# A change to a kernel

A Trainium2 kernel in Tile for eight cores. Each change is traced through the code before it is run; then its result is given, and at the end why.

## The inputs

From the reference program:

~~~python
kernel_name = 'mk_conv_seq_d1_conv_nhwc768_a1ea62'
~~~

The reference program's inputs, by name, type and shape, before any split over the cores:

~~~text
x: bfloat16 [1, 48, 48, 768]
L0_conv_qkv_w: bfloat16 [768, 2304]
L0_conv_qkv_b: bfloat16 [2304]
L0_conv_proj_w: bfloat16 [768, 768]
L0_conv_proj_b: bfloat16 [768]
L0_conv_rel_pos_h: bfloat16 [95, 64]
L0_conv_rel_pos_w: bfloat16 [95, 64]
L0_conv_ln1_g: bfloat16 [768]
L0_conv_ln1_b: bfloat16 [768]
L0_conv_ln2_g: bfloat16 [768]
L0_conv_ln2_b: bfloat16 [768]
L0_conv_mlp_w1: bfloat16 [768, 3072]
L0_conv_mlp_b1: bfloat16 [3072]
L0_conv_mlp_w2: bfloat16 [3072, 768]
L0_conv_mlp_b2: bfloat16 [768]
~~~

## The kernel

This version passes the check below.

~~~python
from contextlib import ExitStack
import numpy as np
import ml_dtypes
import concourse.bass as bass
from concourse import mybir
BF = mybir.dt.bfloat16
F32 = mybir.dt.float32
AF = mybir.ActivationFunctionType
ALU = mybir.AluOpType
AX = mybir.AxisListType
P = 128
TOK = 288
NH = 12
C = 768
HID = 3072
NB = 96
SAFE = 70.0
GROUPS = [list(range(8))]
def input_shard_spec():
    return {"x": (None, ("core_a", "core_b", "hbm"), None, None)}
def _onehot():
    o = np.zeros((64, 18, 8, 16), np.float32)
    for t in range(18):
        for r in range(8):
            h = 6 * r + t // 3
            o[47 - h, t, r, :] = 1.0
    for j in range(16):
        o[48 + 15 - j, :, :, j] = 1.0
    return o.reshape(64, 18 * 128).astype(ml_dtypes.bfloat16)
def kernel(tc, ins, outs):
    nc = tc.nc
    I = {k.replace("L0_conv_", ""): v[(slice(None),) * len(v.shape)] for k, v in ins.items()}
    out_d = outs[0][:, :, :, :].flatten().rearrange("(n c) -> n c", c=C)
    x_d = I["x"].flatten().rearrange("(a p c) -> p a c", a=3, p=NB)
    oneh_d = nc.inline_tensor(_onehot(), name="onehot_keys")
    iden_d = nc.inline_tensor(np.eye(128, dtype=ml_dtypes.bfloat16), name="identity_bf16")
    st = ExitStack()
    cst = st.enter_context(tc.sbuf_pool(name="cst", bufs=1))
    print("sbuf remaining", nc.sbuf_bytes_remaining)
    ident = cst.tile([P, P], BF, name="ident")
    vecT = cst.tile([P, 72], F32, name="vecT")
    vecU = cst.tile([P, 42], F32, name="vecU")
    negh = cst.tile([P, 1], F32, name="negh")
    projw = cst.tile([P, 6, C], BF, name="projw")
    w1 = cst.tile([P, 6, HID], BF, name="w1")
    xb = cst.tile([NB, 3, C], F32, name="xb")
    attnT = cst.tile([P, 6, TOK], BF, name="attnT")
    elp = st.enter_context(tc.sbuf_pool(name="elp", bufs=1))
    offs = [0]
    def early(shape, name, dt=BF):
        n = int(np.prod(shape[1:])) * mybir.dt.size(dt)
        n = (n + 31) // 32 * 32
        t = elp.tile(shape, dt, name=name, offset=offs[0])
        offs[0] += n
        return t
    wqkv = early([P, 3, 3, 6, 256], "wqkv")
    xnT = early([P, 6, TOK], "xnT")
    kst = early([P, 6, TOK], "kst")
    xoff = offs[0]
    xsb = early([NB, 3, C], "xsb")
    pbb = early([NB, C], "pbb")
    vecr = early([30, P], "vecr")
    vecs = early([42, P], "vecs")
    relr = early([P, 2, 64], "relr")
    w2 = elp.tile([P, 24, C], BF, name="w2", offset=0)
    pleft1 = elp.tile([P, 18, 4, 32], BF, name="pleft1", offset=xoff)
    qh = elp.tile([P, 3, TOK], BF, name="qh", offset=36864)
    vh = elp.tile([P, 18, 65], BF, name="vh", offset=36864 + 1728)
    ats = ExitStack()
    atp = ats.enter_context(tc.sbuf_pool(name="atp", bufs=1))
    relT = atp.tile([P, 2, 192], BF, name="relT")
    qaug = atp.tile([P, NH, 3, TOK], BF, name="qaug")
    kaugs = atp.tile([P, 2, 18, P], BF, name="kaugs")
    kaug = [kaugs[:, i] for i in range(2)]
    kgs = atp.tile([P, 6, 8, TOK], BF, name="kgs")
    vst = [atp.tile([P, 3, 260], BF, name=f"vst{i}") for i in range(3)]
    vgs = atp.tile([P, 3, 18, 260], BF, name="vgs")
    attn = atp.tile([P, 2, C], BF, name="attn")
    attn3 = atp.tile([P, C], BF, name="attn3")
    pleft = [atp.tile([P, 18, 4, 32], BF, name="pleft"), pleft1]
    wk = ats.enter_context(tc.sbuf_pool(name="wkA", bufs=2))
    nc.vector.memset(w1[:, 0, 0:512], 0.0)
    nc.vector.memset(relT[:], 0.0)
    nc.vector.memset(qaug[64:128, :, 0, :], 0.0)
    for a in (0, 1, 2):
        (nc.scalar if a == 1 else nc.sync).dma_start(out=xsb[:, a, :], in_=x_d[:, a, :])
    nc.scalar.preload_act_table(AF.Exp)
    nc.sync.dma_start(out=ident[:], in_=iden_d[:, :])
    wq_d = I["qkv_w"].rearrange("(k p) n -> p k n", p=P)
    def load_w(g, s):
        return nc.sync.dma_start(out=wqkv[:, g, s], in_=wq_d[:, :, s * C + g * 256:s * C + g * 256 + 256])
    load_w(0, 1)
    pid = nc.gpsimd.partition_id()
    rows = [("ln1_g", 18, 6), ("ln1_b", 24, 6), ("qkv_b", 0, 18), ("ln2_g", 30, 6), ("ln2_b", 36, 6),
            ("mlp_b2", 42, 6), ("mlp_b1", 48, 24)]
    for n, r0, k in rows[:3]:
        nc.scalar.dma_start(out=vecr[r0:r0 + k, :], in_=I[n].rearrange("(r c) -> r c", c=P))
    nc.gpsimd.memset(relr[:], 0.0)
    nc.gpsimd.memset(negh[:], -0.5)
    nc.gpsimd.dma_start(out=relr[0:53, 0, :], in_=I["rel_pos_h"][bass.ds(pid * 6, 53), :])
    nc.gpsimd.dma_start(out=relr[0:95, 1, :], in_=I["rel_pos_w"][:, :])
    load_w(0, 0)
    load_w(0, 2)
    for i in range(2):
        nc.sync.dma_start(out=kaug[i][64:128], in_=oneh_d[:, :].rearrange("p (t c) -> p t c", c=P))
    nc.sync.dma_start(out=pbb[:], in_=I["proj_b"].partition_broadcast(NB))
    for w_ in (1, 0, 2):
        load_w(1, w_)
    for n, r0, k in rows[3:]:
        nc.sync.dma_start(out=vecs[r0 - 30:r0 - 30 + k, :], in_=I[n].rearrange("(r c) -> r c", c=P))
    def after(dma, ins_):
        tc.add_manual_dep(dma.ins, ins_.ins.name, mybir.DependencyInfo(mybir.DependencyClass.Sync, mybir.DependencyReason.DATA),
                          reason="load later")
    EN = mybir.EngineType
    ms = ExitStack()
    ms.enter_context(tc.manual_schedule(engines={EN.PE, EN.DVE, EN.Activation}))
    ps = ExitStack()
    psS = ps.enter_context(tc.psum_pool(name="psS", bufs=2))
    psV = ps.enter_context(tc.psum_pool(name="psV", bufs=2))
    psM = ps.enter_context(tc.psum_pool(name="psM", bufs=2))
    qn = [0]
    def bank(dt=F32):
        qn[0] += 1
        cols = 512 if dt == F32 else 1024
        if qn[0] % 2:
            return psM.tile([P, cols], dt, name="mm", tag="mm")
        return psV.tile([P, cols], dt, name="pv", tag="pv")
    wide = [True]
    def mmtile(dt=F32, cols=512):
        if wide[0]:
            return bank(dt)
        return psM.tile([P, cols], dt, name="mm", tag="mm")
    def layernorm_stats(src):
        stt = wk.tile([NB, 2, 6], F32, name="stt", tag="stt", bufs=3)
        mv = wk.tile([NB, 2], F32, name="mv", tag="mv", bufs=3)
        rstd = wk.tile([NB, 1], F32, name="rstd", tag="rstd", bufs=3)
        for i in range(2):
            nc.vector.bn_stats(stt[:, i, :], src[:, i * 384:(i + 1) * 384])
        nc.vector.bn_aggr(mv[:], stt[:].rearrange("p a b -> p (a b)"))
        nc.vector.tensor_scalar(mv[:, 1:2], mv[:, 1:2], 1e-5, None, ALU.add)
        nc.gpsimd.tensor_tensor(rstd[:], mv[:, 1:2], negh[0:NB], ALU.pow)
        return mv, rstd
    def layernorm_apply(src, st_, y=None):
        if y is None:
            y = wk.tile([NB, C], BF, name="lny", tag="lny", bufs=3)
        nc.vector.tensor_scalar(y[:], src, st_[0][:, 0:1], st_[1][:], ALU.subtract, ALU.mult)
        return y
    def warm(n, cols=512):
        pw = psM.tile([P, 512], F32, name="mm", tag="mm")
        for _ in range(n):
            nc.tensor.matmul(pw[:, 0:cols], w1[:, 0, 0:P], w1[:, 0, 0:cols], start=True, stop=True)
    warm(72, 64)
    warm(32, 128)
    xp = [psS.tile([P, 1024], F32, name="s", tag="s") for _ in range(2)]
    xpb = [t[:].bitcast(BF) for t in xp]
    def xslot(m):
        o = {0: 0, 1: TOK, 2: 2 * TOK, 3: 1024, 4: 0, 5: TOK}[m]
        return xpb[m // 4][:, o:o + TOK]
    junk = projw[0:NB, 3, :]
    sm = wk.tile([NB, 4], F32, name="sm")
    mv2 = wk.tile([NB, 2], F32, name="mv", tag="mv", bufs=3)
    rs2 = wk.tile([NB, 1], F32, name="rstd", tag="rstd", bufs=3)
    nc.scalar.activation(junk, xsb[:, 2, :], AF.Identity, accum_out=sm[:, 0:1])
    nc.scalar.activation(junk, xsb[:, 2, :], AF.Square, accum_out=sm[:, 1:2])
    lns = [layernorm_stats(xsb[:, a, :]) for a in range(2)]
    nc.vector.tensor_scalar(mv2[:, 0:1], sm[:, 0:1], 1.0 / C, None, ALU.mult)
    nc.vector.tensor_scalar(sm[:, 2:3], sm[:, 1:2], 1.0 / C, 1e-5, ALU.mult, ALU.add)
    ys = [layernorm_apply(xsb[:, 0, :], lns[0], projw[0:NB, 0, :])]
    nc.vector.scalar_tensor_tensor(sm[:, 3:4], mv2[:, 0:1], mv2[:, 0:1], sm[:, 2:3], ALU.mult, ALU.subtract)
    nc.vector.tensor_scalar(mv2[:, 1:2], sm[:, 3:4], -1.0, 1e-5, ALU.mult, ALU.max)
    nc.gpsimd.tensor_tensor(rs2[:], mv2[:, 1:2], negh[0:NB], ALU.pow)
    lns.append((mv2, rs2))
    ys += [layernorm_apply(xsb[:, a, :], lns[a], projw[0:NB, a, :]) for a in (1, 2)]
    for a in range(3):
        for m in range(6):
            nc.tensor.transpose(xslot(m)[:, a * NB:(a + 1) * NB], ys[a][:, m * P:(m + 1) * P], ident[0:NB, 0:NB])
        if a == 1:
            pt0 = mmtile(BF, 1024)
            nc.tensor.transpose(pt0[:, 0:30], vecr[:], ident[0:30, 0:30])
            nc.vector.tensor_copy(vecT[:, 0:30], pt0[:, 0:30])
    pt = mmtile(BF, 1024)
    for i in range(2):
        nc.tensor.transpose(pt[0:64, i * P:(i + 1) * P], relr[:, i, :], ident[:])
    for m in (0, 4, 1, 5, 2, 3):
        if m < 4:
            nc.vector.tensor_scalar(xnT[:, m, :], xslot(m), vecT[:, 18 + m:19 + m], vecT[:, 24 + m:25 + m], ALU.mult, ALU.add)
        else:
            nc.scalar.activation(xnT[:, m, :], xslot(m), AF.Identity, bias=vecT[:, 24 + m:25 + m], scale=vecT[:, 18 + m:19 + m])
    for i in range(2):
        nc.scalar.copy(relT[0:64, i, 64 - 64 * i:192 - 64 * i], pt[0:64, i * P:(i + 1) * P])
    for g in range(3):
        nc.gpsimd.memset(vst[g][:].rearrange("p a (h c) -> p a h c", c=65)[:, :, :, 64:65], 1.0)
    zsel = wk.tile([P, 2], BF, name="zsel", bufs=1)
    sst = wk.tile([P, 4], F32, name="sst", bufs=1)
    kall = wk.tile([P, 8], F32, name="kall", bufs=1)
    flag = wk.tile([1, 1], mybir.dt.int32, name="flag", bufs=1)
    sstb = wk.tile([P, 4], BF, name="sstb", bufs=1)
    smx = wk.tile([4, 1], BF, name="smx", bufs=1)
    mx = wk.tile([1, 4], F32, name="mx", bufs=1)
    ones = wk.tile([1, P], BF, name="ones", bufs=1)
    rjunk = wk.tile([P, 64], BF, name="rjunk", bufs=1)
    half = wk.tile([P, 4], F32, name="half", bufs=1)
    nc.gpsimd.memset(zsel[:], 0.0)
    nc.gpsimd.memset(zsel[0:64, 0:1], 1.0)
    nc.gpsimd.memset(zsel[64:128, 1:2], 1.0)
    nc.gpsimd.memset(sst[:], 0.0)
    nc.gpsimd.memset(ones[:], 1.0)
    nc.gpsimd.memset(half[:], 0.5)
    sq = wqkv[:, 0].rearrange("p a b c -> p (a b c)")[:, 0:12 * TOK].rearrange("p (s m t) -> p s m t", s=2, t=TOK)
    def square(g, n):
        if n < 2:
            q2 = qaug[0:64, 4 * g + n:4 * g + n + 3:2, 0, :]
            nc.vector.tensor_tensor(sq[64 * n:64 * n + 64, 0, 2 * g:2 * g + 2, :], q2, q2, ALU.mult)
        else:
            k2 = kst[:, 2 * g:2 * g + 2, :]
            nc.vector.tensor_tensor(sq[:, 1, 2 * g:2 * g + 2, :], k2, k2, ALU.mult)
    def table_norm(i_):
        nc.scalar.activation(rjunk[:], relr[:, i_, :], AF.Square, accum_out=sst[:, 2 + i_:3 + i_])
    nmx = wk.tile([P, 6], F32, name="nmx", bufs=1)
    def norm_mm(s_, j0):
        pn = mmtile()
        for j in range(2):
            for b, q0 in enumerate((0, 128, 160)):
                o = j * 6 + b * 2
                nc.tensor.matmul(pn[:, o:o + 2], sq[:, s_, j0 + j, q0:q0 + P], zsel[:], start=True, stop=True)
        nc.vector.tensor_reduce(nmx[:, 3 * s_ + j0 // 2:3 * s_ + j0 // 2 + 1], pn[:, 0:12], AX.X, ALU.max)
    def norms():
        nc.vector.tensor_reduce(sst[:, 0:2], nmx[:].rearrange("p (s c) -> p s c", s=2), AX.X, ALU.max)
        kx = wk.tile([P, 1], F32, name="kx", bufs=1)
        nc.gpsimd.tensor_copy(kx[:], sst[:, 1:2])
        n = cc.remote_dma_broadcast_einops(kall[:], kx[:], remote_sem=cc.sems[7], repeat="R p f -> S p (R f)")
        cc.wait_inc(cc.sems[7], n, acquire=[kall[:]])
    def norm_max1():
        nc.vector.tensor_reduce(sst[:, 1:2], kall[:], AX.X, ALU.max)
        nc.vector.tensor_copy(sstb[:], sst[:])
    def norm_max2():
        pt = mmtile(BF, 1024)
        nc.tensor.transpose(pt[0:4, 0:P], sstb[:], ident[:])
        nc.vector.tensor_reduce(smx[:], pt[0:4, 0:P], AX.X, ALU.max)
    def norm_max3():
        pt = mmtile(BF, 1024)
        nc.tensor.transpose(pt[0:1, 0:4], smx[:], ident[0:4, 0:4])
        nc.vector.tensor_copy(mx[:], pt[0:1, 0:4])
        nc.gpsimd.tensor_tensor(mx[:], mx[:], half[0:1], ALU.pow)
        nc.gpsimd.tensor_tensor(mx[:, 1:2], mx[:, 1:2], mx[:, 2:3], ALU.add)
        nc.gpsimd.tensor_tensor(mx[:, 1:2], mx[:, 1:2], mx[:, 3:4], ALU.add)
        nc.gpsimd.tensor_tensor(mx[:, 0:1], mx[:, 0:1], mx[:, 1:2], ALU.mult)
        nc.gpsimd.tensor_scalar(flag[:], mx[:, 0:1], SAFE, None, ALU.is_gt)
    cs = ExitStack()
    cc = cs.enter_context(tc.collective(replica_groups=GROUPS, sems=8,
                                        shared_outs=[kgs[:, p] for p in range(6)] + [vgs[:, g] for g in range(3)] + [kall[:]]))
    sK = {0: cc.sems[0], 1: cc.sems[1], 2: cc.sems[2], 3: cc.sems[2], 4: cc.sems[6], 5: cc.sems[3]}
    sV = [cc.sems[4], cc.sems[5], cc.sems[6]]
    def k_pair(p, pk=None, ks=range(6)):
        g, o = p // 2, (p % 2) * P
        pk = pk or mmtile()
        for k in ks:
            nc.tensor.matmul(pk[:, 0:TOK], wqkv[:, g, 1, k, o:o + P], xnT[:, k, :], start=k == 0, stop=k == 5)
        if 5 not in ks:
            return pk
        nc.vector.tensor_scalar(kst[:, p, :], pk[:, 0:TOK], vecT[:, 6 + p:7 + p], 0.125, ALU.add, ALU.mult)
        return cc.remote_dma_broadcast_einops(kgs[:, p], kst[:, p, :], remote_sem=sK[p], repeat="R p f -> S p R f")
    def q_pair(p):
        g, o = p // 2, (p % 2) * P
        pq = mmtile()
        for k in (0, 4, 1, 2, 5, 3):
            nc.tensor.matmul(pq[:, 0:TOK], wqkv[:, g, 0, k, o:o + P], xnT[:, k, :], start=k == 0, stop=k == 3)
        for e in range(2):
            src = pq[64 * e:64 * e + 64, 0:TOK]
            b = vecT[64 * e:64 * e + 64, p:p + 1]
            if p == 1:
                nc.scalar.activation(qaug[0:64, 2 * p + e, 0, :], src, AF.Identity, bias=b)
            else:
                nc.vector.tensor_scalar(qaug[0:64, 2 * p + e, 0, :], src, b, None, ALU.add)
    def rel_w(h0, nh, rst):
        qv = qaug[0:112, h0:h0 + nh, 0, :]
        wn = 64 // nh
        def width(w0):
            pr = mmtile()
            for w in range(w0, w0 + wn):
                o = (w - w0) * nh * 6
                nc.tensor.matmul(pr[:, o:o + nh * 6], relT[0:112, 1, w:w + P], qv[:, :, w::48], start=True, stop=True)
            dst = rst.rearrange("p h (r w) -> p h r w", w=48)[:, :, :, w0:w0 + wn]
            src = pr[0:48, 0:384].rearrange("p (w h r) -> p h r w", h=nh, r=6)
            (nc.scalar.copy if h0 == 0 and w0 == 16 else nc.vector.tensor_copy)(dst, src)
            if w0 + wn == 48:
                for u in range(3):
                    (nc.gpsimd if h0 == 0 and u == 1 else nc.sync).dma_start(out=qaug[112:128, h0:h0 + nh, u, :], in_=rst[32 - 16 * u:48 - 16 * u])
        return [lambda w0=w0: width(w0) for w0 in range(0, 48, wn)]
    def rel_h(h0, nh=4):
        qv = qaug[0:112, h0:h0 + nh, 0, :]
        def height(r0):
            pr = mmtile()
            for r in range(r0, r0 + 2):
                o = (r - r0) * nh * 48
                nc.tensor.matmul(pr[:, o:o + nh * 48], relT[0:112, 0, r:r + P], qv[:, :, r * 48:(r + 1) * 48], start=True, stop=True)
            dst = qaug[64:112, h0:h0 + nh, 0, r0 * 48:(r0 + 2) * 48].rearrange("p h (r w) -> p h r w", w=48)
            src = pr[64:112, 0:nh * 96].rearrange("p (r h w) -> p h r w", h=nh, w=48)
            (nc.scalar.copy if h0 == 0 and r0 != 2 else nc.vector.tensor_copy)(dst, src)
        return [lambda r0=r0: height(r0) for r0 in (0, 2, 4)]
    def version(h):
        nc.vector.tensor_copy(qaug[0:112, h, 1:3, :], qaug[0:112, h, 0:1, :].to_broadcast([112, 2, TOK]))
    vlast = [None] * 3
    def v_piece(g, a, pv=None, ks=range(6)):
        pv = pv or mmtile()
        if a == 2:
            for k in ks:
                for c in range(4):
                    nc.tensor.matmul(pv[32 * c:32 * c + 32, 0:64], xnT[:, k, 256:288], wqkv[:, g, 2, k, c * 64:c * 64 + 64],
                                     start=k == 0, stop=k == 5, skip_group_check=True)
            for c in range(4):
                vlast[g] = (nc.scalar.copy if g == 0 and c % 2 == 0 else nc.vector.tensor_copy)(
                    vst[g][0:32, 2, c * 65:c * 65 + 64], pv[32 * c:32 * c + 32, 0:64])
            return
        for k in ks:
            nc.tensor.matmul(pv[:, 0:256], xnT[:, k, a * P:(a + 1) * P], wqkv[:, g, 2, k, :], start=k == 0, stop=k == 5)
        if 5 not in ks:
            return pv
        vlast[g] = (nc.scalar.copy if g == 0 else nc.vector.tensor_copy)(vst[g][:, a, :].rearrange("p (h c) -> p h c", c=65)[:, :, 0:64],
                                         pv[:, 0:256].rearrange("p (h c) -> p h c", c=64))
    def v_send(g):
        n = 0
        for a, t in enumerate((8, 8, 2)):
            n += cc.remote_dma_broadcast_einops(vgs[:, g, a * 8:a * 8 + t, :], vst[g][0:t * 16, a, :], remote_sem=sV[g],
                                                repeat="R (t j) c -> S (R j) t c", sizes=dict(t=t, j=16))
        if g < 2:
            cc.wait_inc(sV[g], n, acquire=[vgs[:, g]])
        else:
            cc.wait_inc(sV[g], n + kincs[4], acquire=[vgs[:, g], kgs[:, 4]])
    def kwait(ps_, incs):
        cc.wait_inc(sK[ps_[0]], sum(incs), acquire=[kgs[:, p] for p in ps_])
    def reorder(h):
        ka = kaug[h % 2]
        src = kgs[64 * (h % 2):64 * (h % 2) + 64, h // 2].rearrange("p R (t j) -> p t R j", j=16)
        for i in range(3):
            nc.vector.tensor_copy(ka[0:64, 6 * i:6 * i + 6, :].rearrange("p t (R j) -> p t R j", j=16), src[:, 6 * i:6 * i + 6])
    pvs, ptiles, stiles = {}, {}, {}
    def score(i):
        h, r = divmod(i, 6)
        ka = kaug[h % 2]
        s = stiles[i] = psS.tile([P, 1024], F32, name="s", tag="s")
        for u in range(3):
            for hf in range(2):
                i6 = 2 * u + hf
                o = (i6 // 3) * 512 + (i6 % 3) * 144
                nc.tensor.matmul(s[:, o:o + 144], ka[:, 3 * r + u, :], qaug[:, h, u, hf * 144:hf * 144 + 144], start=True, stop=True)
    def expo(i):
        s = stiles.pop(i)
        p = ptiles[i] = wk.tile([P, 3, TOK], BF, name="p", tag="p", bufs=4)
        return nc.scalar.activation(p[:].rearrange("p a b -> p (a b)").rearrange("p (b c) -> p b c", b=2),
                                    s[:].rearrange("p (b c) -> p b c", b=2)[:, :, 0:432], AF.Exp)
    def pvmm(i):
        h, r = divmod(i, 6)
        if r == 0:
            pvs[h] = psV.tile([P, 512], F32, name="pv", tag="pv")
        pv, p = pvs[h], ptiles.pop(i)
        hg, ho = h // 4, (h % 4) * 65
        nc.vector.tensor_copy(pleft[hg % 2][:, 3 * r:3 * r + 3, h % 4, :], p[:, :, 256:288])
        for u in range(3):
            for n in range(2):
                nc.tensor.matmul(pv[:, n * 65:n * 65 + 65], p[:, u, n * 128:n * 128 + 128], vgs[:, hg, 3 * r + u, ho:ho + 65],
                                 start=(r == 0 and u == 0 and n == 0), stop=(r == 5 and u == 2 and n == 1), skip_group_check=True)
        if r == 5:
            pv3 = pv[:, 0:130].rearrange("p (i c) -> p i c", c=65)
            rc = wk.tile([P, 2, 1], F32, name="rc", tag="rc")
            nc.vector.reciprocal(rc[:], pv3[:, :, 64:65])
            nc.vector.tensor_tensor(attn[:, :, h * 64:h * 64 + 64], pv3[:, :, 0:64], rc[:].to_broadcast([P, 2, 64]), ALU.mult)
    attnl = {}
    def left_mm(g, pl=None, ts=range(18)):
        if pl is None:
            pl = mmtile() if g < 2 else psV.tile([P, 512], F32, name="pv", tag="pv")
        for t in ts:
            for c in range(4):
                nc.tensor.matmul(pl[32 * c:32 * c + 32, 0:65], pleft[g % 2][:, t, c, :], vgs[:, g, t, c * 65:c * 65 + 65],
                                 start=t == 0, stop=t == 17, skip_group_check=True)
        if 17 not in ts:
            return pl
        rl = wk.tile([P, 1], F32, name="rl", tag="rl")
        al = attnl[g] = wk.tile([P, 2, 64], BF, name="al", tag="al")
        nc.vector.reciprocal(rl[:], pl[:, 64:65])
        for e in range(2):
            nc.vector.tensor_scalar(al[:, e, :], pl[:, 0:64], rl[:], None, ALU.mult)
    def left_tr(g):
        pt = mmtile(BF, 1024) if g < 2 else psV.tile([P, 1024], BF, name="pv", tag="pv")
        nc.tensor.transpose(pt[:, 0:P], attnl.pop(g)[:].rearrange("p a b -> p (a b)"), ident[:])
        for m in (2 * g, 2 * g + 1):
            for e in range(2):
                q = slice(64 * e, 64 * e + 64)
                o = 32 * (2 * (m - 2 * g) + e)
                if g < 2:
                    nc.vector.tensor_scalar(attnT[q, m, 256:288], pt[q, o:o + 32], vecT[q, 12 + m:13 + m], None, ALU.add)
                else:
                    nc.scalar.activation(attnT[q, m, 256:288], pt[q, o:o + 32], AF.Identity, bias=vecT[q, 12 + m:13 + m])
    def attn_tr(m):
        pt = mmtile(BF, 1024) if m < 5 else psV.tile([P, 1024], BF, name="pv", tag="pv")
        for i in range(2):
            nc.tensor.transpose(pt[:, i * P:(i + 1) * P], attn[:, i, m * P:(m + 1) * P], ident[:])
        nc.vector.tensor_scalar(attnT[:, m, 0:256], pt[:, 0:256], vecT[:, 12 + m:13 + m], None, ALU.add)
    pps = {}
    def proj_mm(a, ks):
        if a not in pps:
            if a == 0:
                pps[a] = [psM.tile([P, 512], F32, name="mm", tag="mm") for _ in range(2)]
            else:
                t = psS.tile([P, 1024], F32, name="s", tag="s")
                pps[a] = [t[:, 0:512], t[:, 512:1024]]
        for k in ks:
            for n in range(2):
                nc.tensor.matmul(pps[a][n][0:NB, 0:384], attnT[:, k, a * NB:(a + 1) * NB], projw[:, k, n * 384:(n + 1) * 384],
                                 start=k == 0, stop=k == 5, skip_group_check=a < 2)
    def exact_attention():
        flat = pleft[0][:].rearrange("p t c q -> p (t c q)")
        macc = flat[:, 0:6 * TOK].bitcast(F32).rearrange("p (a b) -> p a b", a=3)
        nm = flat[0:1, 6 * TOK:8 * TOK].rearrange("p (a b) -> p a b", a=2)
        oacc = wk.tile([P, 3, 65], F32, name="oacc", bufs=1)
        mf = flat[:, 0:6 * TOK].bitcast(F32).rearrange("p (b c) -> p b c", b=2)
        s_ = psS.tile([P, 1024], F32, name="s", tag="s")
        def scores(e, r, shift):
            for i6 in range(6):
                u, hf = divmod(i6, 2)
                o = (i6 // 3) * 512 + (i6 % 3) * 144
                nc.tensor.matmul(s_[:, o:o + 144], kaugs[:].rearrange("p e t c -> p (e t c)")[:, bass.ds(e * 2304 + r * 384 + u * 128, 128)],
                                 qh[:, u, hf * 144:hf * 144 + 144],
                                 start=i6 % 3 == 0, stop=not shift and i6 % 3 == 2, skip_group_check=True)
            for i6 in range(6 if shift else 0):
                hf = i6 % 2
                o = (i6 // 3) * 512 + (i6 % 3) * 144
                for part in range(2):
                    nc.tensor.matmul(s_[:, o:o + 144], ones[:], nm[:, part, hf * 144:hf * 144 + 144],
                                     start=False, stop=part == 1 and i6 % 3 == 2, skip_group_check=True)
            return s_[:].rearrange("p (b c) -> p b c", b=2)[:, :, 0:432]
        def head(g, pp, e):
            pr = g * 2 + pp
            nc.vector.tensor_copy(qh[:].rearrange("p a b -> p (a b)"),
                                  qaug[:].rearrange("p h a b -> p (h a b)")[:, bass.ds(pr * (6 * TOK) + e * 3 * TOK, 3 * TOK)])
            nc.vector.tensor_copy(vh[:].rearrange("p (o t) c -> p o t c", o=1), vgs[:, bass.ds(g, 1), :, bass.ds(pp * 130 + e * 65, 65)])
            nc.vector.memset(macc, -3.0e38)
            nc.vector.memset(oacc[:], 0.0)
            with tc.For_i(0, 6) as r:
                nc.vector.tensor_tensor(mf, mf, scores(e, r, False), ALU.max)
            nc.vector.tensor_tensor(macc[:, 0, :], macc[:, 0, :], macc[:, 1, :], ALU.max)
            nc.vector.tensor_tensor(macc[:, 0, :], macc[:, 0, :], macc[:, 2, :], ALU.max)
            nc.gpsimd.partition_all_reduce(macc[:, 1, :], macc[:, 0, :], P, bass.bass_isa.ReduceOp.max)
            nc.vector.tensor_scalar(nm[:, 0, :], macc[0:1, 1, :], -1.0, None, ALU.mult)
            nc.vector.tensor_tensor(macc[0:1, 2, :], macc[0:1, 1, :], nm[:, 0, :], ALU.add)
            nc.vector.tensor_scalar(nm[:, 1, :], macc[0:1, 2, :], -1.0, None, ALU.mult)
            with tc.For_i(0, 6) as r:
                s3 = scores(e, r, True)
                p = wk.tile([P, 3, TOK], BF, name="p", tag="p", bufs=4)
                nc.scalar.activation(p[:].rearrange("p a b -> p (a b)").rearrange("p (b c) -> p b c", b=2), s3, AF.Exp)
                pv = psV.tile([P, 512], F32, name="pv", tag="pv")
                for u in range(3):
                    for n, q0 in enumerate((0, 128, 160)):
                        nc.tensor.matmul(pv[:, n * 65:n * 65 + 65], p[:, u, q0:q0 + 128],
                                         vh[:].rearrange("p t c -> p (t c)")[:, bass.ds(r * 195 + u * 65, 65)],
                                         start=u + n == 0, stop=u == 2 and n == 2, skip_group_check=True)
                nc.vector.tensor_tensor(oacc[:], oacc[:], pv[:, 0:195].rearrange("p (i c) -> p i c", c=65), ALU.add)
            rc = wk.tile([P, 3, 1], F32, name="rc", tag="rc")
            nc.vector.reciprocal(rc[:], oacc[:, :, 64:65])
            for i_ in range(3):
                dst = attn[:, i_, bass.ds(pr * 128 + e * 64, 64)] if i_ < 2 else attn3[:, bass.ds(pr * 128 + e * 64, 64)]
                nc.vector.tensor_scalar(dst, oacc[:, i_, 0:64], rc[:, i_, :], None, ALU.mult)
        with tc.For_i(0, 3) as g:
            with tc.For_i(0, 2) as pp:
                for e in range(2):
                    nc.vector.tensor_copy(kaugs[0:64, e].rearrange("p t (R j) -> p t R j", j=16),
                                          kgs[64 * e:64 * e + 64, bass.ds(g * 2 + pp, 1)].rearrange("p o R (t j) -> p (o t) R j", j=16))
                with tc.For_i(0, 2) as e:
                    head(g, pp, e)
        with tc.For_i(0, 6) as m:
            pt = psV.tile([P, 1024], BF, name="pv", tag="pv")
            for i in range(2):
                nc.tensor.transpose(pt[:, i * P:(i + 1) * P], attn[:, i, bass.ds(m * P, P)], ident[:])
            nc.tensor.transpose(pt[:, 256:384], attn3[:, bass.ds(m * P, P)], ident[:])
            aT = attnT[:].rearrange("p m t -> p (m t)")
            nc.vector.tensor_scalar(aT[:, bass.ds(m * TOK, 256)], pt[:, 0:256], vecT[:, bass.ds(m + 12, 1)], None, ALU.add)
            nc.vector.tensor_scalar(aT[:, bass.ds(m * TOK + 256, 32)], pt[:, 352:384], vecT[:, bass.ds(m + 12, 1)], None, ALU.add)
    kincs = {}
    def k_last(p, pk=None, ks=range(6)):
        kincs[p] = k_pair(p, pk, ks)
        if 5 not in ks:
            return kincs[p]
        if p < 2:
            kwait([p], [kincs[p]])
        elif p == 5:
            kwait([p], [kincs[p]])
        elif p == 3:
            kwait([p - 1, p], [kincs[p - 1], kincs[p]])
    def both(*fs):
        def run():
            for f in fs:
                f()
        return run
    def kl(p):
        return lambda: k_last(p)
    def ql(p):
        return lambda: q_pair(p)
    def vl(h):
        return lambda: version(h)
    def in_parts(f, *args):
        box = []
        return [lambda: box.append(f(*args, ks=(0, 1))),
                lambda: f(*args, box[0], (2, 3)),
                lambda: f(*args, box[0], (4, 5))]
    def v_work(g):
        return [lambda a=a: v_piece(g, a) for a in range(2)] + [lambda: (v_piece(g, 2), v_send(g))]
    for f in [ql(0), ql(1), kl(0)] + rel_w(0, 4, w1[0:48, 1, 0:4 * TOK].rearrange("p (h t) -> p h t", h=4)) + rel_h(0):
        f()
    version(0)
    reorder(0)
    for h in (1, 2, 3):
        version(h)
    for f in v_work(0):
        f()
    for s in (1, 0, 2):
        after(load_w(2, s), vlast[0])
    ptv = mmtile(BF, 1024)
    nc.tensor.transpose(ptv[:, 0:42], vecs[:], ident[0:42, 0:42])
    nc.vector.tensor_copy(vecU[:], ptv[:, 0:42])
    wide[0] = False
    rst = w1[0:48, 2, 0:8 * TOK].rearrange("p (h t) -> p h t", h=8)
    vw = v_work(1)
    fill = [kl(1), kl(2), kl(3), ql(2), ql(3), ql(4), ql(5), vw[0]] + rel_w(4, 8, rst) + rel_h(4)
    fill += [both(vw[1], vl(4), vl(5)), both(vw[2], vl(6), vl(7))]
    for n in range(3):
        fill[n + 1] = both(fill[n + 1], lambda n=n: square(0, n), (lambda n=n: table_norm(n)) if n < 2 else (lambda: None))
    score(0)
    score(1)
    for i in range(72):
        e = expo(i)
        if i == 2:
            for a in range(3):
                after(nc.gpsimd.tensor_tensor(xb[:, a, :], xsb[:, a, :], pbb[:], ALU.add), e)
        if i == 18:
            after(nc.sync.dma_start(out=projw[:], in_=I["proj_w"].rearrange("(k p) n -> p k n", p=P)), e)
        if 21 <= i < 39 and i % 3 == 0:
            k = i // 3 - 7
            after(nc.sync.dma_start(out=w1[:, k, :], in_=I["mlp_w1"][k * P:(k + 1) * P, :]), e)
        if i == 19:
            assert not fill, len(fill)
            def left_parts(g):
                box = []
                return [lambda: box.append(left_mm(g, None, range(6))),
                        lambda: left_mm(g, box[0], range(6, 12)),
                        lambda: left_mm(g, box[0], range(12, 18))]
            def nop():
                pass
            fill = in_parts(k_last, 4) + in_parts(v_piece, 2, 0) + in_parts(v_piece, 2, 1)
            fill += [lambda: (v_piece(2, 2), v_send(2))]
            for n in range(3):
                fill[2 * n] = both(fill[2 * n], lambda n=n: square(1, n))
            fill += left_parts(0)
            k5 = in_parts(k_last, 5)
            fill += [both(f, vv) for f, vv in zip(rel_h(8, 2), (lambda: square(2, 0), nop, both(vl(8), vl(9))))]
            fill += [k5[0], nop, k5[1], nop, k5[2]]
            fill += [both(f, vv) for f, vv in zip(rel_h(10, 2), (lambda: square(2, 1), lambda: square(2, 2), both(vl(10), vl(11))))]
            fill += [lambda s_=s_, j0=j0: norm_mm(s_, j0) for s_ in range(2) for j0 in (0, 2, 4)] + [norms]
            assert 19 + len(fill) >= 48
            fill += left_parts(1)
            fill += [lambda: attn_tr(0), norm_max1, lambda: attn_tr(1), norm_max2, lambda: attn_tr(2), norm_max3, lambda: attn_tr(3),
                     lambda: left_tr(0), lambda: attn_tr(4), lambda: left_tr(1)]
            print("fill ends at", 19 + len(fill))
        if fill:
            fill.pop(0)()
            if i == 0:
                fill.pop(0)()
        if i == 69:
            unsafe = nc.values_load(flag[0:1, 0:1], min_val=0, max_val=1)
        if i % 6 == 0 and i < 66:
            reorder(i // 6 + 1)
        if i + 2 < 72:
            score(i + 2)
        if i in (63, 65, 67, 69, 71):
            proj_mm(0, [(i - 63) // 2])
        pvmm(i)
    assert not fill
    w2_d = I["mlp_w2"]
    for k in range(6):
        nc.sync.dma_start(out=w2[:, 4 * k:4 * k + 4, :], in_=w2_d[k * 512:(k + 1) * 512, :].rearrange("(a p) n -> p a n", p=P))
    cs.close()
    left_mm(2)
    attn_tr(5)
    proj_mm(1, range(2))
    left_tr(2)
    proj_mm(0, [5])
    with tc.If(unsafe > 0):
        exact_attention()
        proj_mm(0, range(6))
        proj_mm(1, range(2))
    ats.close()
    tl = st.enter_context(tc.sbuf_pool(name="tl", bufs=1, reuse_waits="tile"))
    wk = st.enter_context(tc.sbuf_pool(name="wkB", bufs=2, reuse_waits="tile"))
    x1 = tl.tile([NB, 3, C], F32, name="x1")
    xn2T = tl.tile([P, 6, 3, NB], BF, name="xn2T")
    hT = tl.tile([P, 24, 3, NB], BF, name="hT")
    yst = tl.tile([NB, 3, C], BF, name="yst")
    og = [tl.tile([NB, 8, C], BF, name="og0"), None, None]
    og[1] = tl.tile([NB, 8, C], BF, name="og1")
    og[2] = tl.tile([NB, 8, C], BF, name="og2")
    fs = ExitStack()
    fc = fs.enter_context(tc.collective(replica_groups=GROUPS, sems=8, shared_outs=[o[:] for o in og]))
    def resid(a):
        for n in range(2):
            c = slice(n * 384, (n + 1) * 384)
            nc.vector.tensor_tensor(x1[:, a, c], pps[a][n][0:NB, 0:384], xb[:, a, c], ALU.add)
    def ln2_tr(a, y):
        if a == 0:
            pts = [bank(BF) for _ in range(2)]
        else:
            t = psS.tile([P, 1024], F32, name="s", tag="s")[:].bitcast(BF)
            pts = [t[:, 0:1024], t[:, 1024:2048]]
        for m in range(6):
            nc.tensor.transpose(pts[m // 4][:, (m % 4) * NB:(m % 4 + 1) * NB], y[:, m * P:(m + 1) * P], ident[0:NB, 0:NB])
        for m in (0, 4, 1, 5, 2, 3):
            s = pts[m // 4][:, (m % 4) * NB:(m % 4 + 1) * NB]
            if m < 4 or a > 0:
                nc.vector.tensor_scalar(xn2T[:, m, a, :], s, vecU[:, m:m + 1], vecU[:, 6 + m:7 + m], ALU.mult, ALU.add)
            else:
                nc.scalar.activation(xn2T[:, m, a, :], s, AF.Identity, bias=vecU[:, 6 + m:7 + m], scale=vecU[:, m:m + 1])
    def mlp1(a, bs=range(24)):
        for b in bs:
            pm = bank()
            for k in (0, 4, 1, 5, 2, 3):
                nc.tensor.matmul(pm[:, 0:NB], w1[:, k, b * P:(b + 1) * P], xn2T[:, k, a, :], start=k == 0, stop=k == 3)
            nc.scalar.activation(hT[:, b, a, :], pm[:, 0:NB], AF.Gelu, bias=vecU[:, 18 + b:19 + b])
    def mlp2_mm(a, m, mid=None):
        pm = bank()
        for k in range(24):
            if k == 12 and mid is not None:
                mid()
            nc.tensor.matmul(pm[:, 0:NB], w2[:, k, m * P:(m + 1) * P], hT[:, k, a, :], start=k == 0, stop=k == 23)
        yT = wk.tile([P, NB], BF, name="yT", tag="yT")
        nc.vector.tensor_scalar(yT[:], pm[:, 0:NB], vecU[:, 12 + m:13 + m], None, ALU.add)
        return yT
    def mlp2_tr(a, m, yT):
        pt = bank(BF)
        nc.tensor.transpose(pt[0:NB, 0:P], yT[:], ident[:])
        nc.vector.tensor_tensor(yst[:, a, m * P:(m + 1) * P], pt[0:NB, 0:P], x1[:, a, m * P:(m + 1) * P], ALU.add)
    out_v = out_d.rearrange("(R a p) c -> a p R c", a=3, p=NB)
    def send(a, c0, c1, sem):
        n = fc.remote_dma_broadcast_einops(og[a][:, :, c0:c1], yst[:, a, c0:c1], remote_sem=fc.sems[sem], repeat="R p f -> S p R f")
        fc.wait_inc(fc.sems[sem], n, acquire=[og[a][:, :, c0:c1]])
    def store(a, c0, c1):
        nc.sync.dma_start(out=out_v[a][:, :, c0:c1], in_=og[a][:, :, c0:c1])
    def mlp2(a, first=None):
        prev = None
        for m in range(6):
            def done(m=m, prev=prev):
                if m > 0:
                    mlp2_tr(a, m - 1, prev)
                if a == 2 and m in (2, 4, 5):
                    c0 = {2: 0, 4: 2, 5: 4}[m]
                    send(a, c0 * P, m * P, {2: 2, 4: 3, 5: 4}[m])
                    if m < 5:
                        store(a, c0 * P, m * P)
            prev = first if m == 0 and first is not None else mlp2_mm(a, m, done)
        def last():
            mlp2_tr(a, 5, prev)
            if a < 2:
                send(a, 0, C, a)
                store(a, 0, C)
            else:
                send(a, 5 * P, C, 5)
                store(a, 4 * P, C)
        return last
    resid(0)
    l0 = layernorm_stats(x1[:, 0, :])
    y0 = layernorm_apply(x1[:, 0, :], l0)
    proj_mm(1, range(2, 6))
    proj_mm(2, range(4))
    nc.scalar.preload_act_table(AF.Gelu)
    ln2_tr(0, y0)
    proj_mm(2, (4, 5))
    resid(1)
    l1 = layernorm_stats(x1[:, 1, :])
    y1 = layernorm_apply(x1[:, 1, :], l1)
    mlp1(0, range(0, 15))
    ln2_tr(1, y1)
    resid(2)
    l2 = layernorm_stats(x1[:, 2, :])
    y2 = layernorm_apply(x1[:, 2, :], l2)
    mlp1(0, range(15, 24))
    mlp1(1, range(0, 12))
    ln2_tr(2, y2)
    mlp1(1, range(12, 24))
    last = mlp2(0)
    y0T = mlp2_mm(1, 0, last)
    last = mlp2(1, y0T)
    mlp1(2, range(0, 2))
    last()
    mlp1(2, range(2, 24))
    mlp2(2)()
    fs.close()
    ms.close()
    ps.close()
    st.close()
~~~

## The check

Each version is built for the chip and then run in the instruction-level simulator with its race detector on. The run must end, and the outputs must be finite and agree with the reference within bounds. A version can fail by a data race, a semaphore race, a deadlock, NaN or inf, wrong values, a read of memory that it has not written, or a refusal by the build. The simulator fills memory that was never written with NaN and refuses most reads of bytes that still belong to an earlier tile. Tile gives a tile its slot at its first write; tiles of one tag take their slots in the order in which the code first writes them, while other ready work may be reordered; a deadlock over slots is found when the kernel is built. The race detector takes semaphore waits and drains, with what follows from them, as order. Queue order serves between TensorE's matmuls and transposes, except in the row-tile case below; on another engine it does not order a compute instruction's write after an earlier compute instruction's read, whatever the distance. It also counts as data races, when nothing orders them, two engines on one PSUM bank and 32-partition quadrant, reads included; two matmuls from different row tiles of one tiling mode into one bank and quadrant; and two Pool instructions in which different Q7 cores both read or both write the same 16 partitions, the cores being counted from each operand's start partition. A wait on an engine's compute instruction covers its earlier compute instructions. Most reads of SBUF or PSUM bytes last written under another tensor's name are refused, padding included.

## Change 1, to the kernel above

~~~diff
--- before.py
+++ after.py
@@ -44,6 +44,8 @@
     projw = cst.tile([P, 6, C], BF, name="projw")
     w1 = cst.tile([P, 6, HID], BF, name="w1")
     xb = cst.tile([NB, 3, C], F32, name="xb")
+    ln2s = [cst.tile([NB, n], F32, name=f"ln2s{n}") for n in (12, 2, 1)]
+    ln2s[0] = ln2s[0][:].rearrange("p (a b) -> p a b", a=2)
     attnT = cst.tile([P, 6, TOK], BF, name="attnT")
     elp = st.enter_context(tc.sbuf_pool(name="elp", bufs=1))
     offs = [0]
@@ -64,6 +66,7 @@
     relr = early([P, 2, 64], "relr")
     w2 = elp.tile([P, 24, C], BF, name="w2", offset=0)
     pleft1 = elp.tile([P, 18, 4, 32], BF, name="pleft1", offset=xoff)
+    x10 = elp.tile([NB, C], F32, name="x10", offset=36864)
     qh = elp.tile([P, 3, TOK], BF, name="qh", offset=36864)
     vh = elp.tile([P, 18, 65], BF, name="vh", offset=36864 + 1728)
     ats = ExitStack()
@@ -130,13 +133,13 @@
         if wide[0]:
             return bank(dt)
         return psM.tile([P, cols], dt, name="mm", tag="mm")
-    def layernorm_stats(src):
-        stt = wk.tile([NB, 2, 6], F32, name="stt", tag="stt", bufs=3)
-        mv = wk.tile([NB, 2], F32, name="mv", tag="mv", bufs=3)
-        rstd = wk.tile([NB, 1], F32, name="rstd", tag="rstd", bufs=3)
+    def layernorm_stats(src, tiles=None):
+        stt = wk.tile([NB, 2, 6], F32, name="stt", tag="stt", bufs=3) if tiles is None else tiles[0]
+        mv = wk.tile([NB, 2], F32, name="mv", tag="mv", bufs=3) if tiles is None else tiles[1]
+        rstd = wk.tile([NB, 1], F32, name="rstd", tag="rstd", bufs=3) if tiles is None else tiles[2]
         for i in range(2):
             nc.vector.bn_stats(stt[:, i, :], src[:, i * 384:(i + 1) * 384])
-        nc.vector.bn_aggr(mv[:], stt[:].rearrange("p a b -> p (a b)"))
+        nc.vector.bn_aggr(mv[:], stt[:, :, :].rearrange("p a b -> p (a b)"))
         nc.vector.tensor_scalar(mv[:, 1:2], mv[:, 1:2], 1e-5, None, ALU.add)
         nc.gpsimd.tensor_tensor(rstd[:], mv[:, 1:2], negh[0:NB], ALU.pow)
         return mv, rstd
@@ -583,14 +586,24 @@
     proj_mm(1, range(2))
     left_tr(2)
     proj_mm(0, [5])
+    x1 = [x10[:], None, None]
+    def resid(a):
+        for n in range(2):
+            c = slice(n * 384, (n + 1) * 384)
+            nc.vector.tensor_tensor(x1[a][:, c], pps[a][n][0:NB, 0:384], xb[:, a, c], ALU.add)
+    resid(0)
+    l0 = layernorm_stats(x1[0], ln2s)
     with tc.If(unsafe > 0):
         exact_attention()
         proj_mm(0, range(6))
         proj_mm(1, range(2))
+        resid(0)
+        layernorm_stats(x1[0], ln2s)
     ats.close()
     tl = st.enter_context(tc.sbuf_pool(name="tl", bufs=1, reuse_waits="tile"))
     wk = st.enter_context(tc.sbuf_pool(name="wkB", bufs=2, reuse_waits="tile"))
-    x1 = tl.tile([NB, 3, C], F32, name="x1")
+    x1t = tl.tile([NB, 2, C], F32, name="x1")
+    x1[1:] = [x1t[:, 0, :], x1t[:, 1, :]]
     xn2T = tl.tile([P, 6, 3, NB], BF, name="xn2T")
     hT = tl.tile([P, 24, 3, NB], BF, name="hT")
     yst = tl.tile([NB, 3, C], BF, name="yst")
@@ -599,10 +612,6 @@
     og[2] = tl.tile([NB, 8, C], BF, name="og2")
     fs = ExitStack()
     fc = fs.enter_context(tc.collective(replica_groups=GROUPS, sems=8, shared_outs=[o[:] for o in og]))
-    def resid(a):
-        for n in range(2):
-            c = slice(n * 384, (n + 1) * 384)
-            nc.vector.tensor_tensor(x1[:, a, c], pps[a][n][0:NB, 0:384], xb[:, a, c], ALU.add)
     def ln2_tr(a, y):
         if a == 0:
             pts = [bank(BF) for _ in range(2)]
@@ -626,16 +635,19 @@
     def mlp2_mm(a, m, mid=None):
         pm = bank()
         for k in range(24):
-            if k == 12 and mid is not None:
+            if k == (12 if a == 2 and m >= 4 else 24) and mid is not None:
                 mid()
+                mid = None
             nc.tensor.matmul(pm[:, 0:NB], w2[:, k, m * P:(m + 1) * P], hT[:, k, a, :], start=k == 0, stop=k == 23)
         yT = wk.tile([P, NB], BF, name="yT", tag="yT")
         nc.vector.tensor_scalar(yT[:], pm[:, 0:NB], vecU[:, 12 + m:13 + m], None, ALU.add)
+        if mid is not None:
+            mid()
         return yT
     def mlp2_tr(a, m, yT):
         pt = bank(BF)
         nc.tensor.transpose(pt[0:NB, 0:P], yT[:], ident[:])
-        nc.vector.tensor_tensor(yst[:, a, m * P:(m + 1) * P], pt[0:NB, 0:P], x1[:, a, m * P:(m + 1) * P], ALU.add)
+        nc.vector.tensor_tensor(yst[:, a, m * P:(m + 1) * P], pt[0:NB, 0:P], x1[a][:, m * P:(m + 1) * P], ALU.add)
     out_v = out_d.rearrange("(R a p) c -> a p R c", a=3, p=NB)
     def send(a, c0, c1, sem):
         n = fc.remote_dma_broadcast_einops(og[a][:, :, c0:c1], yst[:, a, c0:c1], remote_sem=fc.sems[sem], repeat="R p f -> S p R f")
@@ -663,22 +675,20 @@
                 send(a, 5 * P, C, 5)
                 store(a, 4 * P, C)
         return last
-    resid(0)
-    l0 = layernorm_stats(x1[:, 0, :])
-    y0 = layernorm_apply(x1[:, 0, :], l0)
+    y0 = layernorm_apply(x1[0], l0)
     proj_mm(1, range(2, 6))
     proj_mm(2, range(4))
     nc.scalar.preload_act_table(AF.Gelu)
     ln2_tr(0, y0)
     proj_mm(2, (4, 5))
     resid(1)
-    l1 = layernorm_stats(x1[:, 1, :])
-    y1 = layernorm_apply(x1[:, 1, :], l1)
+    l1 = layernorm_stats(x1[1])
+    y1 = layernorm_apply(x1[1], l1)
     mlp1(0, range(0, 15))
     ln2_tr(1, y1)
     resid(2)
-    l2 = layernorm_stats(x1[:, 2, :])
-    y2 = layernorm_apply(x1[:, 2, :], l2)
+    l2 = layernorm_stats(x1[2])
+    y2 = layernorm_apply(x1[2], l2)
     mlp1(0, range(15, 24))
     mlp1(1, range(0, 12))
     ln2_tr(2, y2)
~~~

### Trace

1. Hunks in order.
- `ln2s` adds three F32 tiles to `cst`, shapes [96,12], [96,2] and [96,1]; the first is replaced by a 3-D view.
- `x10` is a new `elp` tile [96,768] F32 at offset 36864.
- `layernorm_stats` takes optional tiles, and `stt[:]` becomes `stt[:, :, :]`.
- `resid(0)` and its statistics move before `tc.If(unsafe > 0)` and are repeated at the end of its body.
- `x1` becomes a list: `x10`, then two rows of a `tl` tile.
- `mlp2_mm` calls `mid` after the `yT` write, except for a == 2 with m >= 4, where it stays at k == 12.
- The tail uses `x1[a]`.

2. Space. `cst` was 256+288+192+32+9216+36864+9216+3456 = 59520 bytes per partition. The `early` tiles end at 27648+3456+3456+4608+1536+256+256+256 = 41472. `atp` is 768+20736+9216+27648+4704+28096+3072+1536+4608 = 100384. `wkA` is near 9504 with 32-byte rounding. The sum is 210880, and `ln2s` adds 64+32+32 = 128, giving 211008. The Trainium skill gives about 208 KiB usable, which is 212992. `x10` ends at 36864+3072 = 39936, inside `elp`. Later, `x1t` is 3072 bytes smaller than the old tile. Space holds.

3. Operands of the statistics. `ln2s[0]` is a [96,2,6] view, so `stt[:, i, :]` has six elements, and `stt[:, :, :]` rearranges to 12 columns for tile or view alike. `mv` is `ln2s[1]` and `rstd` is `ln2s[2]`. `bn_stats` writes both halves before `bn_aggr` reads. The Pool `pow` touches SBUF only. `layernorm_apply` then reads `l0`, which is these two tiles. They sit in `cst`, so `ats.close()` does not free them. Shapes and writers are in order.

4. Is `pps[0]` complete when the early `resid(0)` reads it? The loop runs `proj_mm(0, [(i - 63) // 2])` for k = 0..4, and `proj_mm(0, [5])` with stop comes before `resid(0)`. Column block 5 of `attnT` is written by `attn_tr(5)` and `left_tr(2)`, both earlier. `xb` was written at i == 2. In the branch, `proj_mm(0, range(6))` restarts both banks at k == 0, and the second `resid(0)` follows. Tile tracks the PSUM read before that rewrite. Data are right on both paths.

5. The `psM` tag. `pps[0]` owns both `mm` slots. The next `mm` use is `bank(BF)` in `ln2_tr(0, y0)`, written after the last `resid(0)`. No new slot knot appears there.

6. `mid` motion. For a = 0, m = 0, `done` does nothing useful. At m = 1, `yT(1)` is written, then `mlp2_tr(0, 0, prev)` reads `yT(0)`: two tiles, two slots. At m = 2, `yT(2)` takes the slot of `yT(0)`, already consumed. At m = 5, `yT(5)` replaces `yT(3)`, whose transpose ran after m = 4. `mlp2_mm(1, 0, last)` holds `yT(0,5)` and `yT(1,0)`, and `mlp2(1, y0T)` transposes the latter at m = 1. Every `mid` is called once: k never reaches 24, so the trailing call runs, while for a == 2, m = 4 and 5 it runs at 12 and `mid = None` blocks a repeat. `bank()` still gives pm, pt, pm, pt. Sends at m = 2, 4, 5 still follow the transposes of columns they ship. This hunk is clean.

7. Who else owns bytes 36864..39936? `xsb` spans 34560..39168 and `pbb` 39168..40704; their last reads are the `xb` adds at i == 2. `pleft1` spans 34560..39168, and its last reader is `left_mm(1, ...)`, popped from `fill` inside the loop; g = 2 uses `pleft[0]`. These lifetimes end before the first `x10` write. `w2` covers 0..36864 and stops exactly where `x10` begins. Those neighbours close.

8. Two remain: `qh = elp.tile(..., offset=36864)` covers 36864..38592 entirely within `x10`, and `vh` at 38592 runs to 40932, overlapping through 39936. Both are first written in `head`, inside the `If`: `nc.vector.tensor_copy(qh[:]...` and `nc.vector.tensor_copy(vh[:]...`. So the traced order is: `x10` written by the first `resid(0)`; `qh` and `vh` written; `x10` written again by the second `resid(0)`; `x10` read by `layernorm_apply(x1[0], l0)` and by `mlp2_tr(0, m, yT)` for m = 0..5.

9. Does a data view of this close? On the untaken path, `qh` is not written at run time and `x10` retains the first result. On the taken path, the second `resid(0)` rewrites both 384-column halves before anything reads. As values, both paths are correct, and no read finds bytes under the name `qh`.

10. Does the slot view close? Tile generates one release per tile, and that release depends on all accessors of the tile. `x10` obtains its bytes at its first write, before the branch. Its accessors continue in the branch after `exact_attention()` and far beyond it, to `mlp2_tr(0, 5, ...)`. The first write of `qh` wants bytes `x10` still holds, so it needs the release of `x10`. That release needs the second `resid(0)`, which is behind `qh` on the manually scheduled vector engine and in the same branch, and needs reads after the branch as well. The cycle is `qh` write → `x10` release → later `x10` accesses → end of the branch → `qh` write.

11. Is the cycle avoided if `unsafe` is 0? Slot waits are settled while building, for instructions in the branch too, so the runtime flag does not remove it. Do old tiles show an interleaved overlap that would settle this? `wqkv` to `w2`, `xsb` to `pleft1`, and `pleft1` to `qh` each end before the successor starts; reuse with interleaving goes through views of one tile, such as `macc` and `mf` on `pleft[0]`. How offset tiles are handed over is not in the printed code. Address-only dependencies would let this version pass; release by tile would not.

12. Weighing. PSUM use, statistics, space and reordered transposes all close. The one serious point is that `x10`'s lifetime encloses those of `qh` and `vh` over the same bytes. By the release rule this is a slot deadlock, met at build, before any simulation. The forecast is D; the chief alternative is a pass, with the second `resid(0)` restoring the overwritten bytes.

Verdict before the run: it deadlocks (chance of passing: 42 in 100).

### Result

The version deadlocked.

~~~text
concourse.bass_interp.DeadlockException: Deadlock detected!
Tile qh_122 (needed by I-2467, BassTileLoopBlock from kernel.py::466) is waiting for a slot of tag 'offset=36864 bytes=1728 bufs=1 align_bytes=32' of pool 'elp' (bufs=1); live tiles on the bytes of that tag's free slots: x10_121.
If tiles on the same bytes must be live at the same time, give one of them other bytes, for example with offset= or a larger ring window.
Core 0 deadlocked waiting for tile slot qh_122 (space=SB, bytes=221184, tag=Some("offset=36864 bytes=1728 bufs=1 align_bytes=32_elp_109")) in instruction I-2467
Core 0, ins I-2582, BassTileLoopBlock from kernel.py::473 deadlocked waiting for instruction I-2580, InstTensorScalarPtr from kernel.py::465 to complete in instruction I-2582
Core 0, ins I-2582, BassTileLoopBlock from kernel.py::473 deadlocked waiting for instruction I-2581, InstTensorScalarPtr from kernel.py::465 to complete in instruction I-2582
Core 0, ins I-2582, BassTileLoopBlock from kernel.py::473 deadlocked waiting for instruction I-2514, BassTileBranchHintPlaceholder from kernel.py::442 to start in instruction I-2582
Core 0, ins I-2582, BassTileLoopBlock from kernel.py::473 deadlocked waiting for instruction I-2467, BassTileLoopBlock from kernel.py::466 to start in instruction I-2582
Core 0, ins I-2582, BassTileLoopBlock from kernel.py::473 deadlocked waiting for instruction I-2497, BassTileBranchHintPlaceholder from kernel.py::471 to start in instruction I-2582
Core 0, ins I-2582, BassTileLoopBlock from kernel.py::473 deadlocked waiting for instruction I-2538, BassTileBranchHintPlaceholder from kernel.py::450 to start in instruction I-2582
Core 0, ins I-2582, BassTileLoopBlock from kernel.py::473 deadlocked waiting for instruction I-2494, BassTileBranchHintPlaceholder from kernel.py::471 to start in instruction I-2582
Core 0, ins I-2582, BassTileLoopBlock from kernel.py::473 deadlock
~~~

## Trying a fix

Step 10 found it: qh_122's slot at offset 36864, 1728 bytes, is held by x10_121, so loop I-2467 cannot start. The repair must part x10 from qh and, by step 8, vh. Moving x10 into cst would exceed the about 208 KiB usable; qh fits a "p" slot.

~~~diff
--- before.py
+++ after.py
@@ -68,6 +68,5 @@
     pleft1 = elp.tile([P, 18, 4, 32], BF, name="pleft1", offset=xoff)
     x10 = elp.tile([NB, C], F32, name="x10", offset=36864)
-    qh = elp.tile([P, 3, TOK], BF, name="qh", offset=36864)
-    vh = elp.tile([P, 18, 65], BF, name="vh", offset=36864 + 1728)
+    vh = elp.tile([P, 18, 65], BF, name="vh", offset=36864 + 3072)
     ats = ExitStack()
     atp = ats.enter_context(tc.sbuf_pool(name="atp", bufs=1))
@@ -417,4 +416,5 @@
         nm = flat[0:1, 6 * TOK:8 * TOK].rearrange("p (a b) -> p a b", a=2)
         oacc = wk.tile([P, 3, 65], F32, name="oacc", bufs=1)
+        qh = wk.tile([P, 3, TOK], BF, name="qh", tag="p", bufs=4)
         mf = flat[:, 0:6 * TOK].bitcast(F32).rearrange("p (b c) -> p b c", b=2)
         s_ = psS.tile([P, 1024], F32, name="s", tag="s")
~~~

x10 ends at 39936, where vh now starts; vh ends at 42276, so elp grows by about 832 bytes and the total reaches 211840 of about 212,800. Tile qh has the exact shape of p, whose four slots are all consumed before the branch, and three remain for the inner loop. The risks are a slot shared between an outer tile and loop tiles, and a fault in the repeated statistics that the deadlock hid. A pass is more likely. Chance of passing: 80 in 100.

The patched version passed the check.

The pass confirms that the separate bytes and the shared "p" slot remove the slot cycle; the patched version was not run on a chip. The patch cures the fault and keeps the whole change. It costs one of four "p" slots in the exact branch and 832 bytes. The two hunks were not tested singly. Nothing printed shows whether that branch was taken. Swapping `vh` to 36864 and `x10` to 39232 would cost the same bytes.

## Why change 1 failed

The deciding rule is Tile's: a tile takes its slot at its first write, and frees it only after all its accessors, those in and behind the conditional block included. The order is settled while building, so the flag's value has no say. Before the change these lines were safe because the earlier owners of the bytes of `qh` and `vh`, namely `xsb`, `pbb`, `vecr` and `pleft1`, had all seen their last use before `head`.

On a chip. The build stops while the instructions are being ordered, so no program exists and nothing reaches a chip.

The trace in hindsight. Steps 8 and 10 decide the case, and both hold.

Step 11 left open how offset tiles are handed over and allowed that address-only dependencies would let the version pass. The message settles that: the tile's slot is waited for, and the wait is found while building. Step 9's view that the values would come out right on both paths was not tested on the failing version. The patched version passed with the second `resid(0)` in place, but the result does not say which path it took.

To carry over. When a tile is added at a fixed offset, compare its byte range with every tile that is first written before its last use and last used after its own first write. Include tiles first written inside a conditional block, because the untaken branch is ordered at build too. If such a tile overlaps it, give the two different bytes, or reorder the code so that one sees its last use before the other is first written, and, if the one is written before a conditional block or loop and the other is first written inside it, before that block or loop.
